# Start-up of the first unit: three weight chunks enter the matmul unmasked, with the mask and the identity applied after the matmul; chunk order and eviction split reworked

A Trainium2 kernel in raw Bass, reviewed for correctness before it was run.

## The reference

~~~python
import numpy as np
import jax
import jax.numpy as jnp
def _softmax(x, axis=-1):
    return jax.nn.softmax(x, axis=axis)
def _gelu(x):
    return jax.nn.gelu(x, approximate=True)
def _silu(x):
    return jax.nn.silu(x)
def _sigmoid(x):
    return jax.nn.sigmoid(x)
def _layernorm(x, axis=-1, eps=1e-05):
    m = jnp.mean(x, axis=axis, keepdims=True)
    v = jnp.var(x, axis=axis, keepdims=True)
    return (x - m) / jnp.sqrt(v + eps)
def _scatter_add(tgt, idx, src, axis=0):
    return tgt.at[idx].add(src)
def _segment_sum(src, seg, n):
    return jax.ops.segment_sum(src, seg, n)
kernel_name = 'mk_cond_resid_d1_seqx_r2_b8e4bc'
def setup_inputs(seed: int=0):
    np.random.seed(seed)
    _w = jnp.asarray
    def _rec_inputs():
        import jax
        import jax.numpy as jnp
        _rk = jax.random.key(seed)
        x = 7.22e-05 + 1 * jax.random.normal(jax.random.fold_in(_rk, 1), (128, 128, 512), jnp.float32)
        _lenS = 128 - jax.random.randint(jax.random.fold_in(_rk, 7), (128,), 0, max(1, 128 // 4) + 1, jnp.int32)
        _lenS2 = 128 - jax.random.randint(jax.random.fold_in(_rk, 8), (128,), 0, max(1, 128 // 4) + 1, jnp.int32)
        cond_8 = jax.random.uniform(jax.random.fold_in(_rk, 11), (128, 8), jnp.float32, 0.0, 0.999837)
        return (x, cond_8)
    x, cond_8 = _rec_inputs()
    def _L0_cond_setup():
        import jax, jax.numpy as jnp
        import numpy as np
        key = jax.random.key(seed)
        k1, k2, k3, k4, k5 = jax.random.split(key, 5)
        B, N, T, O, G = (32, 128, 512, 512, 8)
        x = jax.random.normal(k1, (B, N, T), dtype=jnp.float32)
        y = jax.random.uniform(k2, (B, G), dtype=jnp.float32)
        weight = jax.random.normal(k3, (G, O, T), dtype=jnp.float32) * (1.0 / np.sqrt(T))
        mask = jax.random.uniform(k4, (O, T), dtype=jnp.float32)
        bias = jax.random.normal(k5, (O,), dtype=jnp.float32)
        return {'x': x, 'y': y, 'weight': weight, 'mask': mask, 'bias': bias}
    _L0_cond_all = _L0_cond_setup()
    _L0_cond_in = {k: v for k, v in _L0_cond_all.items() if k in ('weight', 'mask', 'bias')}
    del _L0_cond_all
    return {'x': x, 'cond_8': cond_8, 'L0_cond_weight': _L0_cond_in['weight'], 'L0_cond_mask': _L0_cond_in['mask'], 'L0_cond_bias': _L0_cond_in['bias']}
def reference(x, cond_8, L0_cond_weight, L0_cond_mask, L0_cond_bias):
    import jax
    import jax.numpy as jnp
    def _L0_cond_ref(x, y, weight, mask, bias):
        import jax, jax.numpy as jnp
        import numpy as np
        masked_w = weight * mask[None, :, :]
        w_bot = jnp.einsum('bg,got->bot', y, masked_w)
        return jnp.einsum('bnt,bot->bno', x, w_bot) + bias
    x = x + _L0_cond_ref(x, cond_8, L0_cond_weight, L0_cond_mask, L0_cond_bias)
    return x
_drawn_inputs = setup_inputs
def setup_inputs(seed=0):
    import zlib
    import numpy as np
    out = dict(_drawn_inputs(seed))
    spreads = {}
    factors = {}
    for name, (base, spread) in spreads.items():
        noise = np.random.default_rng([zlib.crc32(name.encode()), seed]).standard_normal(out[name].shape)
        drawn = base * np.exp(spread * noise) if base else spread * noise
        out[name] = jnp.asarray(drawn.astype(out[name].dtype))
    for name, factor in factors.items():
        out[name] = (out[name] * factor).astype(out[name].dtype)
    return out
~~~

## The kernel before

This version passed the check below.

~~~python
import concourse.bass as bass
from concourse import mybir
from contextlib import ExitStack
P = 128
NB, NN, NT, NO, NG = 128, 128, 512, 512, 8
W = 32
SL = 256
SLICES = NO // SL
WINDOWS = NB // W
KT = NT // P
UNITS = WINDOWS * SLICES
GB = 2
GROUPS = W // GB
STEPS = UNITS * GROUPS
CO = 16
CS = SL // CO
BURSTS = UNITS * CS
TR = 32
TO = TR // NG
TILES = P // TR
BANK = 512
BANKS = 8
assert CS == GROUPS
XRING = 10
MASKN = 2
OUTB = 6
WARM = 7
HALF = CS // 2
EARLY = GROUPS // 2
PIECES = [(0, _g, 0, HALF) for _g in range(EARLY)] + [(0, _g, HALF, CS) for _g in range(EARLY)]
PIECES += [(0, _g, 0, CS) for _g in range(EARLY, GROUPS)]
PIECES += [(_u, _g, 0, CS) for _u in range(1, UNITS) for _g in range(GROUPS)]
LAST = len(PIECES) - 1
DONE_WITH = {(_u, _g): _m for _m, (_u, _g, _, _) in enumerate(PIECES)}
def bursts_before(m):
    if m < EARLY:
        return {2: (8, 9), 4: (10, 11), 6: (12, 13), 7: (14, 15)}.get(m, ())
    n = m - EARLY
    if n == 0:
        return (CS,)
    return () if n % 2 else tuple(b for b in (n + CS - 1, n + CS) if b < BURSTS)
AHEAD = {1, 3, 5, 7, 8, 10, 12, 14}
OWN_X = 2 * EARLY + GROUPS - EARLY
X_LEAD = 4
TAKEN = [(_b, _j) for _b in range(HALF) for _j in range(TILES)]
for _m in range(LAST + 1):
    TAKEN += [(_b, _j) for _b in bursts_before(_m) for _j in range(TILES)] + [(_m, None)]
TAKEN.append((LAST + 1, None))
BANK_OF = {_key: _i for _i, _key in enumerate(TAKEN)}
def on_vector(b, j):
    return j == 3 or j == 1 and b >= BY_VECTOR
def parts_of(b):
    if b % CS < CS - 1 and b != HALF - 1:
        return tuple((j, 0, GROUPS) for j in range(TILES))
    return tuple((j, at, at + GROUPS // 2) for at in (0, GROUPS // 2) for j in range(TILES))
BY_VECTOR = 2
DONE, _count = {}, [0, 0]
for _b in range(BURSTS):
    for _j, _, _g in parts_of(_b):
        _count[on_vector(_b, _j)] += 1
        DONE[_b, _j, _g] = _count[on_vector(_b, _j)]
LAST_UNIT = (WINDOWS - 1) * GROUPS
LOAD_W_AT = {LAST_UNIT - GROUPS + 14 + _c: _c for _c in range(0, CS, 2)}
def cond_resid_kernel(nc: bass.Bass, x, xn, w, mask, bias, yblk, eye, out):
    fp32 = mybir.dt.float32
    bf16 = mybir.dt.bfloat16
    ALU = mybir.AluOpType
    ACT = mybir.ActivationFunctionType
    ctx = ExitStack()
    with ctx:
        def sb(name, shape, dt):
            return ctx.enter_context(nc.sbuf_tensor(name, shape, dt))
        def sem(name):
            return ctx.enter_context(nc.semaphore(name))
        wbot = sb("wbot", [P, CS * GROUPS * KT * GB * CO], fp32)
        sums = wbot[:, :].rearrange("p (i q k h o) -> p i q k h o", i=CS, q=GROUPS, k=KT, h=GB)
        wm = sb("wm", [P, CS, NT], fp32)
        xs = sb("xs", [P, XRING, GB, KT, NN], fp32)
        staged = sb("staged", [P, OUTB, BANK], fp32)
        mask_sb = sb("mask_sb", [P, MASKN, NT], fp32)
        bias_sb = sb("bias_sb", [P, NO], fp32)
        y_sb = sb("y_sb", [P, WINDOWS, W * TO], fp32)
        eye_sb = sb("eye_sb", [P, P // CO + 1, P], bf16)
        ones_sb = eye_sb[:, P // CO, :]
        first_mask = xs[:, 2:2 + CS // 2, :, :, :].rearrange("p a b k n -> p (a b) (k n)")
        zeros = staged[:, 0, :].bitcast(bf16)
        ps = [ctx.enter_context(nc.psum_tensor(f"ps{i}", [P, BANK], fp32)) for i in range(BANKS)]
        s_zeros = sem("s_zeros")
        s_y = sem("s_y")
        s_y_rest = sem("s_y_rest")
        s_blank = sem("s_blank")
        s_eye = sem("s_eye")
        s_bias = sem("s_bias")
        s_w = [sem(f"s_w{i}") for i in range(CS)]
        s_mask = [sem(f"s_mask{i}") for i in range(CS)]
        s_mul_v = sem("s_mul_v")
        s_mul_p = sem("s_mul_p")
        s_x = [sem(f"s_x{i}") for i in range(XRING)]
        s_xn = [sem(f"s_xn{i}") for i in range(OUTB)]
        s_xb = sem("s_xb")
        s_s1 = sem("s_s1")
        s_ev_v = sem("s_ev_v")
        s_ev_a = sem("s_ev_a")
        s_s2 = sem("s_s2")
        s_o = sem("s_o")
        s_out = [sem(f"s_out{i}") for i in range(OUTB)]
        block = ctx.enter_context(nc.Block())
        def tile_ready(eng, b, j):
            eng.wait_ge(s_s1, b * TILES + j + 1)
            if b >= CS:
                u, c = divmod(b, CS)
                eng.wait_ge(s_s2, DONE_WITH[u - 1, c] + 1)
        def tile_place(b, j, first, end):
            u, c = divmod(b, CS)
            o = slice(j * TO, (j + 1) * TO)
            if u % 2:
                return sums[:, first:end, c, :, :, o].rearrange("p g k h o -> p (k h) g o")
            return sums[:, c, first:end, :, :, o].rearrange("p g k h o -> p (k h) g o")
        def tile_sums(b, j, first, end):
            return ps[BANK_OF[b, j] % BANKS][:, :].rearrange("p (a g o) -> p a g o", g=GROUPS, o=TO)[:, :, first:end, :]
        def tile_evicted(eng, b, j, end):
            eng.wait_ge(s_ev_v if on_vector(b, j) else s_ev_a, DONE[b, j, end])
        def masked(eng, s, c):
            if s == 0 and c < BY_VECTOR:
                eng.wait_ge(s_mul_v, c + 1)
            else:
                eng.wait_ge(s_mul_p, s * CS + c + 1 - BY_VECTOR)
        def multiply_mask(eng, s, c):
            lead = LEAD[c] if s == 0 else c - c % 2
            eng.wait_ge(s_w[lead], 16 * (s + 1))
            eng.wait_ge(s_mask[lead], 16 * (s + 1))
            by = first_mask[:, c, :] if s == 0 else mask_sb[:, c % MASKN, :]
            return eng.tensor_tensor(wm[:, c, :], wm[:, c, :], by, ALU.mult)
        def rows_of(array, m):
            u, g, c, end = PIECES[m]
            return array[u * GROUPS + g, :, c * CO * GB:end * CO * GB]
        def staged_of(m):
            u, g, c, end = PIECES[m]
            return staged[:, m % OUTB, 0:(end - c) * CO * GB]
        def stored(eng, m):
            eng.wait_ge(s_out[m % OUTB], 16 * (m // OUTB + 1))
        @block.sync
        def _(eng):
            def load_w(s, c, count):
                if s:
                    eng.wait_ge(s_s1, ((WINDOWS * s - 1) * CS + c + count) * TILES)
                eng.dma_start(wm[:, c:c + count, :], w[s, :, c:c + count, :]).then_inc(s_w[c], 16)
                if s:
                    if c >= MASKN:
                        masked(eng, s, c - 1)
                    eng.dma_start(mask_sb[:, 0:count, :], mask[s, :, c:c + count, :]).then_inc(s_mask[c], 16)
                elif c:
                    eng.dma_start(first_mask[:, c:c + count, :], mask[s, :, c:c + count, :]).then_inc(s_mask[c], 16)
            def load_x(n):
                if n >= XRING:
                    eng.wait_ge(s_s2, DONE_WITH[divmod(n - XRING, GROUPS)] + 1)
                elif n >= 2:
                    masked(eng, 0, n * 2 - 3)
                u, g = divmod(n, GROUPS)
                eng.dma_start(xs[:, n % XRING, :, :, :], x[u % WINDOWS * GROUPS + g]).then_inc(s_x[n % XRING], 16)
            def load_xn(m):
                stored(eng, m - OUTB)
                eng.dma_start(staged_of(m), rows_of(xn, m)).then_inc(s_xn[m % OUTB], 16)
            for c in range(HALF):
                load_w(0, c, 1)
            load_x(0)
            load_x(1)
            load_w(0, 8, 2)
            load_x(2)
            load_x(3)
            load_w(0, 10, 2)
            load_x(4)
            load_x(5)
            load_w(0, 12, 2)
            load_x(6)
            load_w(0, 14, 2)
            for n in range(7, XRING):
                load_x(n)
            for n in range(XRING, STEPS):
                load_x(n)
                if n in LOAD_W_AT:
                    load_w(1, LOAD_W_AT[n], 2)
                m = DONE_WITH[divmod(n - XRING, GROUPS)] + X_LEAD
                if m >= OWN_X:
                    load_xn(m)
            for m in range(DONE_WITH[divmod(STEPS - 1 - XRING, GROUPS)] + X_LEAD + 1, LAST + 1):
                load_xn(m)
        @block.scalar
        def _(eng):
            def evict(b):
                for j, first, end in parts_of(b):
                    if not on_vector(b, j):
                        tile_ready(eng, b, j)
                        eng.activation(tile_place(b, j, first, end), tile_sums(b, j, first, end),
                                       ACT.Copy).then_inc(s_ev_a, 1)
            def store_out(m):
                eng.wait_ge(s_o, m + 1)
                eng.dma_start(rows_of(out, m), staged_of(m)).then_inc(s_out[m % OUTB], 16)
            def store_last():
                for h in range(GB):
                    eng.wait_ge(s_o, LAST + h + 1)
                    eng.dma_start(out[STEPS - 1, :, h * SL:(h + 1) * SL],
                                  staged[:, LAST % OUTB, h * SL:(h + 1) * SL]).then_inc(s_out[LAST % OUTB], 16)
            eng.dma_start(y_sb[:, 0, :], yblk[0]).then_inc(s_y, 16)
            eng.dma_start(first_mask[:, 0, :], mask[0, :, 0, :]).then_inc(s_mask[0], 16)
            eng.wait_ge(s_blank, 1)
            for j in range(TILES):
                eng.dma_start(eye_sb[j * TR:j * TR + TO, :, :].rearrange("p v t -> p (v t)").bitcast(fp32),
                              eye[j]).then_inc(s_eye, 16)
            for b in range(HALF):
                evict(b)
                if b == HALF - 2:
                    eng.dma_start(bias_sb[:, :], bass.AP(tensor=bias.tensor, offset=bias.offset,
                                                         ap=[[0, P], [1, NO]])).then_inc(s_bias, 16)
            kept = 0
            for m in range(LAST + 1):
                if m == 5:
                    eng.dma_start(y_sb[:, 1:WINDOWS, :],
                                  yblk[1:WINDOWS].rearrange("w p c -> p w c")).then_inc(s_y_rest, 16)
                for i, b in enumerate(bursts_before(m)):
                    evict(b)
                    if i == 0:
                        for t in range(kept, m):
                            store_out(t)
                        kept = m
                if m - kept >= 2:
                    for t in range(kept, m):
                        store_out(t)
                    kept = m
            for t in range(kept, LAST):
                store_out(t)
            store_last()
            for i in range(OUTB):
                count = len(range(i, LAST + 1, OUTB)) + (GB - 1 if i == LAST % OUTB else 0)
                eng.wait_ge(s_out[i], 16 * count)
        @block.gpsimd
        def _(eng):
            eng.memset(eye_sb[:, :, :].rearrange("p v t -> p (v t)").bitcast(fp32), 0.0).then_inc(s_blank, 1)
            for s in range(SLICES):
                for c in range(CS):
                    if s or c >= BY_VECTOR:
                        multiply_mask(eng, s, c).then_inc(s_mul_p, 1)
        @block.vector
        def _(eng):
            def evict(b):
                for j, first, end in parts_of(b):
                    if on_vector(b, j):
                        tile_ready(eng, b, j)
                        eng.tensor_copy(tile_place(b, j, first, end), tile_sums(b, j, first, end)).then_inc(s_ev_v, 1)
            def bias_of(m):
                u, g, c, end = PIECES[m]
                o = u // WINDOWS * SL + c * CO
                width = (end - c) * CO
                return bias_sb[:, o:o + width].unsqueeze(1).to_broadcast([P, GB, width])
            def by_batch(at):
                return at.rearrange("p (b o) -> p b o", b=GB)
            def add_bias_to_x(m):
                slot = m % OUTB
                eng.wait_ge(s_xn[slot], 16 * len(range(m, OWN_X - 1, -OUTB)))
                eng.tensor_tensor(by_batch(staged_of(m)), by_batch(staged_of(m)), bias_of(m), ALU.add).then_inc(s_xb, 1)
            def add_sums(m):
                if m == 0:
                    eng.wait_ge(s_bias, 16)
                if m >= OWN_X:
                    eng.wait_ge(s_xb, m - OWN_X + 1)
                elif m >= OUTB:
                    stored(eng, m - OUTB)
                if m < LAST:
                    eng.wait_ge(s_s2, m + 1)
                    at = by_batch(staged_of(m))
                    total = ps[BANK_OF[m, None] % BANKS][:, 0:staged_of(m).shape[1]]
                    eng.tensor_tensor(at, by_batch(total), at if m >= OWN_X else bias_of(m), ALU.add).then_inc(s_o, 1)
                    return
                for h in range(GB):
                    at = staged_of(m)[:, h * SL:(h + 1) * SL]
                    eng.wait_ge(s_s2, m + h + 1)
                    eng.tensor_tensor(at, ps[BANK_OF[m + h, None] % BANKS][:, 0:SL], at, ALU.add).then_inc(s_o, 1)
            eng.memset(staged[:, 0, :], 0.0).then_inc(s_zeros, 1)
            for c in range(BY_VECTOR):
                multiply_mask(eng, 0, c).then_inc(s_mul_v, 1)
            for b in range(HALF):
                evict(b)
            for m in range(LAST + 1):
                for b in bursts_before(m):
                    evict(b)
                if OWN_X <= m + 2 <= LAST:
                    add_bias_to_x(m + 2)
                add_sums(m)
        @block.tensor
        def _(eng):
            def room(key):
                i = BANK_OF[key]
                if i >= BANKS:
                    b, j = TAKEN[i - BANKS]
                    if j is None:
                        eng.wait_ge(s_o, b + 1)
                    else:
                        tile_evicted(eng, b, j, GROUPS)
                return ps[i % BANKS]
            def burst(b):
                u, c = divmod(b, CS)
                s, win = divmod(u, WINDOWS)
                own = s * SL // P + c * CO // P
                rows = [slice(j * TR, (j + 1) * TR) for j in range(TILES)]
                bank = [ps[BANK_OF[b, j] % BANKS] for j in range(TILES)]
                ahead, behind = b in AHEAD, u == 0 and b not in AHEAD
                others = [k for k in range(KT) if k != own]
                def add_x():
                    if b == 0:
                        eng.wait_ge(s_eye, 16 * TILES)
                    for j in range(TILES):
                        if ahead:
                            room((b, j))
                        ins = eng.matmul(bank[j][:, own * P:(own + 1) * P], eye_sb[rows[j], c % (P // CO), :],
                                         ones_sb[rows[j], :], start=ahead, stop=behind)
                        if behind:
                            ins.then_inc(s_s1, 1)
                if b == 0:
                    eng.wait_ge(s_y, 16)
                if b == CS:
                    eng.wait_ge(s_y_rest, 16)
                if win == 0:
                    masked(eng, s, c)
                if ahead:
                    add_x()
                for k in [own] + others if ahead else others + [own]:
                    for j in range(TILES):
                        if not ahead and k == others[0]:
                            room((b, j))
                        ins = eng.matmul(bank[j][:, k * P:(k + 1) * P], wm[rows[j], c, k * P:(k + 1) * P],
                                         y_sb[rows[j], win, :], start=not (ahead and k == own),
                                         stop=not (behind and k == own))
                        if not behind and k == (others[-1] if ahead else own):
                            ins.then_inc(s_s1, 1)
                if behind:
                    add_x()
            def piece(m):
                u, g, c, end = PIECES[m]
                n = u * GROUPS + g
                width = (end - c) * CO
                eng.wait_ge(s_x[n % XRING], 16 * (n // XRING + 1))
                if g in (0, EARLY):
                    for j in range(TILES):
                        tile_evicted(eng, u * CS + end - 1, j, g + EARLY)
                bank = room((m, None))
                for h in range(GB):
                    if m == LAST and h:
                        bank = room((m + h, None))
                    at_h = 0 if m == LAST else h * width
                    for k in range(KT):
                        at = sums[:, g, c:end, k, h, :] if u % 2 else sums[:, c:end, g, k, h, :]
                        ins = eng.matmul(bank[:, at_h:at_h + width], xs[:, n % XRING, h, k, :], at,
                                         start=(k == 0), stop=(k == KT - 1))
                    if m == LAST or h == GB - 1:
                        ins.then_inc(s_s2, 1)
            eng.wait_ge(s_zeros, 1)
            for _ in range(WARM):
                eng.matmul(ps[BANKS - 1][:, :], zeros[:, 0:P], zeros[:, 0:BANK], start=True, stop=True)
            for b in range(HALF):
                burst(b)
            for m in range(LAST + 1):
                for b in bursts_before(m):
                    burst(b)
                piece(m)
LEAD = {_c: _c if _c < HALF else _c - _c % 2 for _c in range(CS)}
def kernel(x, cond_8, L0_cond_weight, L0_cond_mask, L0_cond_bias):
    import numpy as np
    import concourse.bacc as bacc
    from concourse.bass_utils import run_bass_kernel_spmd
    fp32 = mybir.dt.float32
    nc = bacc.Bacc("TRN2", target_bir_lowering=False, num_devices=1, dynamic_dma_scratch_size=64)
    y = np.asarray(cond_8).T
    a = {
        "x": np.asarray(x).reshape(NB // GB, GB, NN, KT, P).transpose(0, 4, 1, 3, 2),
        "xn": np.asarray(x).reshape(NB // GB, GB, NN, SLICES, SL).transpose(3, 0, 2, 1, 4).reshape(STEPS, NN, GB * SL),
        "w": np.asarray(L0_cond_weight).reshape(NG, SLICES, CS, CO, NT).transpose(1, 3, 0, 2, 4)
        .reshape(SLICES, P, CS, NT),
        "mask": np.broadcast_to(np.asarray(L0_cond_mask).reshape(SLICES, CS, CO, 1, NT).transpose(0, 2, 3, 1, 4),
                                (SLICES, CO, NG, CS, NT)).reshape(SLICES, P, CS, NT),
        "bias": np.asarray(L0_cond_bias),
    }
    blocks = np.zeros((WINDOWS, CO, NG, GB, GROUPS, TO), y.dtype)
    for o in range(CO):
        blocks[:, o, :, :, :, o % TO] = y.reshape(NG, WINDOWS, GROUPS, GB).transpose(1, 0, 3, 2)
    a["yblk"] = blocks.reshape(WINDOWS, P, W * TO)
    eye = np.zeros((TILES, TO, P // CO + 1, P), np.uint16)
    for j in range(TILES):
        for o in range(TO):
            eye[j, o, P // CO, o::TO] = 0x3F80
            for v in range(P // CO):
                eye[j, o, v, v * CO + j * TO + o] = 0x3F80
    a["eye"] = eye.reshape(TILES, TO, (P // CO + 1) * P).view(np.float32)
    arrays, aps = {}, {}
    for name, v in a.items():
        arrays[f"in_{name}"] = v = np.ascontiguousarray(v)
        aps[name] = nc.dram_tensor(f"in_{name}", v.shape, mybir.dt.from_np(v.dtype), kind="ExternalInput").ap()
    out = nc.dram_tensor("out", (STEPS, NN, GB * SL), fp32, kind="ExternalOutput").ap()
    cond_resid_kernel(nc, aps["x"], aps["xn"], aps["w"], aps["mask"], aps["bias"], aps["yblk"], aps["eye"], out)
    r = run_bass_kernel_spmd(nc, [arrays], core_ids=[0])
    got = r.results[0]["out"].reshape(SLICES, NB // GB, NN, GB, SL)
    full = np.ascontiguousarray(got.transpose(1, 3, 2, 0, 4)).reshape(NB, NN, NO)
    first = got[0, :EARLY].reshape(EARLY, NN, 2, GB, SL // 2).transpose(0, 3, 1, 2, 4)
    full[:EARLY * GB, :, :SL] = first.reshape(EARLY * GB, NN, SL)
    return full
~~~

## The change

The first bursts no longer wait for the weight-times-mask product. Chunks 0, 2 and 4 go through TensorE as soon as their weights land. VectorE multiplies their sums by a transposed mask while evicting them, and GpSimd adds the identity term that carries the residual. Their ordinary masks arrive later through `mask_sb`, so that `wm` is masked before unit 1 uses those chunks. All mask products are now on GpSimd, those of slice 0 in the order `MASKED`.

~~~diff
--- before.py
+++ after.py
@@ -38,31 +38,34 @@
     n = m - EARLY
     if n == 0:
         return (CS,)
     return () if n % 2 else tuple(b for b in (n + CS - 1, n + CS) if b < BURSTS)
-AHEAD = {1, 3, 5, 7, 8, 10, 12, 14}
+AHEAD = {7, 8, 10, 12, 14}
 OWN_X = 2 * EARLY + GROUPS - EARLY
 X_LEAD = 4
 TAKEN = [(_b, _j) for _b in range(HALF) for _j in range(TILES)]
 for _m in range(LAST + 1):
     TAKEN += [(_b, _j) for _b in bursts_before(_m) for _j in range(TILES)] + [(_m, None)]
 TAKEN.append((LAST + 1, None))
 BANK_OF = {_key: _i for _i, _key in enumerate(TAKEN)}
+BARE = (0, 2, 4)
+MASKED = tuple(_c for _c in range(CS) if _c not in BARE) + BARE
 def on_vector(b, j):
-    return j == 3 or j == 1 and b >= BY_VECTOR
+    if b < BARE[-1] + 2:
+        return b in BARE
+    return j % 2 == 1
 def parts_of(b):
     if b % CS < CS - 1 and b != HALF - 1:
         return tuple((j, 0, GROUPS) for j in range(TILES))
     return tuple((j, at, at + GROUPS // 2) for at in (0, GROUPS // 2) for j in range(TILES))
-BY_VECTOR = 2
 DONE, _count = {}, [0, 0]
 for _b in range(BURSTS):
     for _j, _, _g in parts_of(_b):
         _count[on_vector(_b, _j)] += 1
         DONE[_b, _j, _g] = _count[on_vector(_b, _j)]
 LAST_UNIT = (WINDOWS - 1) * GROUPS
 LOAD_W_AT = {LAST_UNIT - GROUPS + 14 + _c: _c for _c in range(0, CS, 2)}
-def cond_resid_kernel(nc: bass.Bass, x, xn, w, mask, bias, yblk, eye, out):
+def cond_resid_kernel(nc: bass.Bass, x, xn, w, mask, mask_t, bias, yblk, eye, out):
     fp32 = mybir.dt.float32
     bf16 = mybir.dt.bfloat16
     ALU = mybir.AluOpType
     ACT = mybir.ActivationFunctionType
@@ -82,8 +85,11 @@
         y_sb = sb("y_sb", [P, WINDOWS, W * TO], fp32)
         eye_sb = sb("eye_sb", [P, P // CO + 1, P], bf16)
         ones_sb = eye_sb[:, P // CO, :]
         first_mask = xs[:, 2:2 + CS // 2, :, :, :].rearrange("p a b k n -> p (a b) (k n)")
+        BT = len(BARE) * CO
+        mask_t_sb = first_mask[:, 0, 0:KT * GB * BT].rearrange("p (a o) -> p a o", o=BT)
+        one_sb = first_mask[:, 0, KT * GB * BT:KT * GB * BT + BT // 2].bitcast(bf16)
         zeros = staged[:, 0, :].bitcast(bf16)
         ps = [ctx.enter_context(nc.psum_tensor(f"ps{i}", [P, BANK], fp32)) for i in range(BANKS)]
         s_zeros = sem("s_zeros")
         s_y = sem("s_y")
@@ -92,10 +98,12 @@
         s_eye = sem("s_eye")
         s_bias = sem("s_bias")
         s_w = [sem(f"s_w{i}") for i in range(CS)]
         s_mask = [sem(f"s_mask{i}") for i in range(CS)]
-        s_mul_v = sem("s_mul_v")
-        s_mul_p = sem("s_mul_p")
+        s_mul = sem("s_mul")
+        s_mask_t = sem("s_mask_t")
+        s_one = sem("s_one")
+        s_late = [sem(f"s_late{c}") for c in BARE]
         s_x = [sem(f"s_x{i}") for i in range(XRING)]
         s_xn = [sem(f"s_xn{i}") for i in range(OUTB)]
         s_xb = sem("s_xb")
         s_s1 = sem("s_s1")
@@ -120,17 +128,19 @@
             return ps[BANK_OF[b, j] % BANKS][:, :].rearrange("p (a g o) -> p a g o", g=GROUPS, o=TO)[:, :, first:end, :]
         def tile_evicted(eng, b, j, end):
             eng.wait_ge(s_ev_v if on_vector(b, j) else s_ev_a, DONE[b, j, end])
         def masked(eng, s, c):
-            if s == 0 and c < BY_VECTOR:
-                eng.wait_ge(s_mul_v, c + 1)
-            else:
-                eng.wait_ge(s_mul_p, s * CS + c + 1 - BY_VECTOR)
+            eng.wait_ge(s_mul, len(MASKED) + c + 1 if s else MASKED.index(c) + 1)
         def multiply_mask(eng, s, c):
             lead = LEAD[c] if s == 0 else c - c % 2
             eng.wait_ge(s_w[lead], 16 * (s + 1))
-            eng.wait_ge(s_mask[lead], 16 * (s + 1))
-            by = first_mask[:, c, :] if s == 0 else mask_sb[:, c % MASKN, :]
+            if s == 0 and c in BARE:
+                eng.wait_ge(s_late[BARE.index(c)], 16)
+                eng.wait_ge(s_s1, (c + 1) * TILES)
+                by = mask_sb[:, BARE.index(c) % MASKN, :]
+            else:
+                eng.wait_ge(s_mask[lead], 16 * (1 if lead in BARE else s + 1))
+                by = first_mask[:, c, :] if s == 0 else mask_sb[:, c % MASKN, :]
             return eng.tensor_tensor(wm[:, c, :], wm[:, c, :], by, ALU.mult)
         def rows_of(array, m):
             u, g, c, end = PIECES[m]
             return array[u * GROUPS + g, :, c * CO * GB:end * CO * GB]
@@ -145,20 +155,25 @@
                 if s:
                     eng.wait_ge(s_s1, ((WINDOWS * s - 1) * CS + c + count) * TILES)
                 eng.dma_start(wm[:, c:c + count, :], w[s, :, c:c + count, :]).then_inc(s_w[c], 16)
                 if s:
-                    if c >= MASKN:
-                        masked(eng, s, c - 1)
+                    masked(eng, *((s, c - 1) if c >= MASKN else (s - 1, MASKED[-1])))
                     eng.dma_start(mask_sb[:, 0:count, :], mask[s, :, c:c + count, :]).then_inc(s_mask[c], 16)
-                elif c:
+                elif c > 1 and c not in BARE:
                     eng.dma_start(first_mask[:, c:c + count, :], mask[s, :, c:c + count, :]).then_inc(s_mask[c], 16)
             def load_x(n):
                 if n >= XRING:
                     eng.wait_ge(s_s2, DONE_WITH[divmod(n - XRING, GROUPS)] + 1)
                 elif n >= 2:
                     masked(eng, 0, n * 2 - 3)
+                    if n == 2:
+                        eng.wait_ge(s_one, len(BARE))
                 u, g = divmod(n, GROUPS)
                 eng.dma_start(xs[:, n % XRING, :, :, :], x[u % WINDOWS * GROUPS + g]).then_inc(s_x[n % XRING], 16)
+            def load_late(i):
+                if i >= MASKN:
+                    masked(eng, 0, BARE[i - MASKN])
+                eng.dma_start(mask_sb[:, i % MASKN, :], mask[0, :, BARE[i], :]).then_inc(s_late[i], 16)
             def load_xn(m):
                 stored(eng, m - OUTB)
                 eng.dma_start(staged_of(m), rows_of(xn, m)).then_inc(s_xn[m % OUTB], 16)
             for c in range(HALF):
@@ -173,10 +188,14 @@
             load_x(5)
             load_w(0, 12, 2)
             load_x(6)
             load_w(0, 14, 2)
-            for n in range(7, XRING):
-                load_x(n)
+            load_x(7)
+            load_late(0)
+            load_late(1)
+            load_x(8)
+            load_x(9)
+            load_late(2)
             for n in range(XRING, STEPS):
                 load_x(n)
                 if n in LOAD_W_AT:
                     load_w(1, LOAD_W_AT[n], 2)
@@ -201,9 +220,10 @@
                     eng.wait_ge(s_o, LAST + h + 1)
                     eng.dma_start(out[STEPS - 1, :, h * SL:(h + 1) * SL],
                                   staged[:, LAST % OUTB, h * SL:(h + 1) * SL]).then_inc(s_out[LAST % OUTB], 16)
             eng.dma_start(y_sb[:, 0, :], yblk[0]).then_inc(s_y, 16)
-            eng.dma_start(first_mask[:, 0, :], mask[0, :, 0, :]).then_inc(s_mask[0], 16)
+            eng.dma_start(first_mask[:, 0, 0:KT * GB * BT + BT // 2], mask_t).then_inc(s_mask_t, 16)
+            eng.dma_start(first_mask[:, 1, :], mask[0, :, 1, :]).then_inc(s_mask[1], 16)
             eng.wait_ge(s_blank, 1)
             for j in range(TILES):
                 eng.dma_start(eye_sb[j * TR:j * TR + TO, :, :].rearrange("p v t -> p (v t)").bitcast(fp32),
                               eye[j]).then_inc(s_eye, 16)
@@ -235,19 +255,37 @@
                 eng.wait_ge(s_out[i], 16 * count)
         @block.gpsimd
         def _(eng):
             eng.memset(eye_sb[:, :, :].rearrange("p v t -> p (v t)").bitcast(fp32), 0.0).then_inc(s_blank, 1)
-            for s in range(SLICES):
+            def add_one(b):
+                at = sums[:, b, :, 0, :, :]
+                o = BARE.index(b) * CO
+                eng.wait_ge(s_ev_v, DONE[b, TILES - 1, GROUPS])
+                eng.tensor_tensor(at, at, one_sb[:, o:o + CO].unsqueeze(1).unsqueeze(1).to_broadcast([P, GROUPS, GB, CO]),
+                                  ALU.add).then_inc(s_one, 1)
+            for c in MASKED:
+                multiply_mask(eng, 0, c).then_inc(s_mul, 1)
+                if c - 3 in BARE:
+                    add_one(c - 3)
+            for s in range(1, SLICES):
                 for c in range(CS):
-                    if s or c >= BY_VECTOR:
-                        multiply_mask(eng, s, c).then_inc(s_mul_p, 1)
+                    multiply_mask(eng, s, c).then_inc(s_mul, 1)
         @block.vector
         def _(eng):
             def evict(b):
                 for j, first, end in parts_of(b):
                     if on_vector(b, j):
                         tile_ready(eng, b, j)
-                        eng.tensor_copy(tile_place(b, j, first, end), tile_sums(b, j, first, end)).then_inc(s_ev_v, 1)
+                        if b in BARE:
+                            o = BARE.index(b) * CO + j * TO
+                            by = mask_t_sb[:, :, o:o + TO].unsqueeze(2).to_broadcast([P, KT * GB, GROUPS, TO])
+                            if b == BARE[0]:
+                                eng.wait_ge(s_mask_t, 16)
+                            eng.tensor_tensor(tile_place(b, j, first, end), tile_sums(b, j, first, end), by,
+                                              ALU.mult).then_inc(s_ev_v, 1)
+                        else:
+                            eng.tensor_copy(tile_place(b, j, first, end),
+                                            tile_sums(b, j, first, end)).then_inc(s_ev_v, 1)
             def bias_of(m):
                 u, g, c, end = PIECES[m]
                 o = u // WINDOWS * SL + c * CO
                 width = (end - c) * CO
@@ -275,10 +313,8 @@
                     at = staged_of(m)[:, h * SL:(h + 1) * SL]
                     eng.wait_ge(s_s2, m + h + 1)
                     eng.tensor_tensor(at, ps[BANK_OF[m + h, None] % BANKS][:, 0:SL], at, ALU.add).then_inc(s_o, 1)
             eng.memset(staged[:, 0, :], 0.0).then_inc(s_zeros, 1)
-            for c in range(BY_VECTOR):
-                multiply_mask(eng, 0, c).then_inc(s_mul_v, 1)
             for b in range(HALF):
                 evict(b)
             for m in range(LAST + 1):
                 for b in bursts_before(m):
@@ -302,12 +338,12 @@
                 s, win = divmod(u, WINDOWS)
                 own = s * SL // P + c * CO // P
                 rows = [slice(j * TR, (j + 1) * TR) for j in range(TILES)]
                 bank = [ps[BANK_OF[b, j] % BANKS] for j in range(TILES)]
-                ahead, behind = b in AHEAD, u == 0 and b not in AHEAD
+                ahead, behind = b in AHEAD, u == 0 and b not in AHEAD and b not in BARE
                 others = [k for k in range(KT) if k != own]
                 def add_x():
-                    if b == 0:
+                    if b == 1:
                         eng.wait_ge(s_eye, 16 * TILES)
                     for j in range(TILES):
                         if ahead:
                             room((b, j))
@@ -318,9 +354,11 @@
                 if b == 0:
                     eng.wait_ge(s_y, 16)
                 if b == CS:
                     eng.wait_ge(s_y_rest, 16)
-                if win == 0:
+                if b in BARE:
+                    eng.wait_ge(s_w[c], 16)
+                elif win == 0 or u == 1 and c in BARE:
                     masked(eng, s, c)
                 if ahead:
                     add_x()
                 for k in [own] + others if ahead else others + [own]:
@@ -341,8 +379,10 @@
                 eng.wait_ge(s_x[n % XRING], 16 * (n // XRING + 1))
                 if g in (0, EARLY):
                     for j in range(TILES):
                         tile_evicted(eng, u * CS + end - 1, j, g + EARLY)
+                if m == 0:
+                    eng.wait_ge(s_one, len(BARE))
                 bank = room((m, None))
                 for h in range(GB):
                     if m == LAST and h:
                         bank = room((m + h, None))
@@ -378,8 +418,15 @@
         "mask": np.broadcast_to(np.asarray(L0_cond_mask).reshape(SLICES, CS, CO, 1, NT).transpose(0, 2, 3, 1, 4),
                                 (SLICES, CO, NG, CS, NT)).reshape(SLICES, P, CS, NT),
         "bias": np.asarray(L0_cond_bias),
     }
+    bare = [c * CO + o for c in BARE for o in range(CO)]
+    mask_t = np.broadcast_to(np.asarray(L0_cond_mask)[bare].reshape(len(bare), KT, 1, P).transpose(3, 1, 2, 0),
+                             (P, KT, GB, len(bare))).reshape(P, KT * GB * len(bare))
+    one = np.zeros((P, len(bare)), np.uint16)
+    for i, o in enumerate(bare):
+        one[o, i] = 0x3F80
+    a["mask_t"] = np.concatenate([mask_t, one.view(np.float32)], axis=1)
     blocks = np.zeros((WINDOWS, CO, NG, GB, GROUPS, TO), y.dtype)
     for o in range(CO):
         blocks[:, o, :, :, :, o % TO] = y.reshape(NG, WINDOWS, GROUPS, GB).transpose(1, 0, 3, 2)
     a["yblk"] = blocks.reshape(WINDOWS, P, W * TO)
@@ -394,9 +441,9 @@
     for name, v in a.items():
         arrays[f"in_{name}"] = v = np.ascontiguousarray(v)
         aps[name] = nc.dram_tensor(f"in_{name}", v.shape, mybir.dt.from_np(v.dtype), kind="ExternalInput").ap()
     out = nc.dram_tensor("out", (STEPS, NN, GB * SL), fp32, kind="ExternalOutput").ap()
-    cond_resid_kernel(nc, aps["x"], aps["xn"], aps["w"], aps["mask"], aps["bias"], aps["yblk"], aps["eye"], out)
+    cond_resid_kernel(nc, aps["x"], aps["xn"], aps["w"], aps["mask"], aps["mask_t"], aps["bias"], aps["yblk"], aps["eye"], out)
     r = run_bass_kernel_spmd(nc, [arrays], core_ids=[0])
     got = r.results[0]["out"].reshape(SLICES, NB // GB, NN, GB, SL)
     full = np.ascontiguousarray(got.transpose(1, 3, 2, 0, 4)).reshape(NB, NN, NO)
     first = got[0, :EARLY].reshape(EARLY, NN, 2, GB, SL // 2).transpose(0, 3, 1, 2, 4)
~~~

## The check

The check is the build for the chip, then a run in the instruction-level simulator with its race detector on. The run must end, and the outputs must be finite and agree with the reference within bounds. The ways it can end:

A. it passes
B. a data race: two accesses to the same memory (SBUF, PSUM or DRAM) that nothing orders, a PSUM bank conflict among them
C. a semaphore race: a wait that different increments can meet, or an increment or clear that is not ordered with a wait and can change what the wait sees
D. deadlock or hang: instructions wait on each other for ever, whether the build finds the cycle, the simulator stops, or the run times out
E. NaN or inf turns up in an output or on the way
F. wrong values: finite, but they differ from the reference by more than the check allows
G. a read of memory that was never written or still holds another tile's data, or an access out of bounds
H. the build refuses the kernel: no space, an operand or instruction that the hardware rules do not allow, or a check of the builder such as low-precision accumulation
I. the chip stops the program with an error

## The review, before the run

**Slot 2 of `xs` (highest risk).** `first_mask[:, 0, 0:408]` now holds `mask_t` (384 words) and the bf16 identity (24 words). The writer is the ScalarE-queue DMA on `s_mask_t`.
- VectorE waits `s_mask_t` at burst 0. GpSimd reads `one_sb` only after `s_ev_v` reaches `DONE[b, 3, 16]`, which is 4, 8 and 12, so it inherits that wait.
- `load_x(2)` overwrites rows 0 and 1. It waits `s_mul >= 1` for row 1 and `s_one >= 3`. The third `add_one` has waited `s_ev_v >= 12`, so all VectorE reads are also over.
- Slots 3 to 9 wait on odd chunks 3, 5, ..., 15, whose `MASKED.index` also covers the even row of the slot. Rows 2 and 4 are never written or read.

**`wm` chunks 0, 2, 4.** TensorE waits `s_w[c] >= 16`. GpSimd masks the chunk in place after `s_s1 >= (c + 1) * TILES` (4, 12, 20), when that burst has finished reading. Bursts 16, 18 and 20 wait for `s_mul` 14, 15 and 16 through `u == 1 and c in BARE`. Units 2 and 3 follow in queue order.

**`mask_sb`.** Late loads 0 and 1 fill slots 0 and 1. Load 2 reuses slot 0 after `masked(eng, 0, 0)`, which is `s_mul >= 14`. The slice 1 load at `c = 0` waits `masked(0, 4)`, which is 16. Each late load has its own semaphore.

**Counts.** `s_mask[0]`, `[2]` and `[4]` get nothing in slice 0, so slice 1 waits 16 there. `s_mask[6]` and the even ones from 8 get 32 and are waited at 32. Even `s_w` reach 32. `s_mul` has one producer, with 16 increments per slice. A bare burst is neither `ahead` nor `behind`, so its `own` matmuls give exactly four `s_s1` increments.

**`sums`.** `add_one` rewrites `sums[:, b, :, 0]` after all four VectorE tiles. Piece 0 waits `s_one >= 3`; later pieces are in TensorE order, and the unit 1 eviction inherits this through `s_s2`. The scalar and vector counts at burst 7 still cover bursts 0 to 6, because `DONE` is rebuilt from the new `on_vector`.

**Deadlock.**
- GpSimd runs 1, 3, add 0, 5, add 2, 6, 7, add 4. Each add needs a burst whose own needs come earlier in that list; burst 3 needs only `s_mul >= 2` and the eviction of burst 1, and burst 4 needs only its weights and the eviction of burst 2.
- The sync queue blocks at `load_x(2)` with all eight first weights and masks 3, 5, 6 and 7 already issued; mask 1 and `mask_t` are on the other queue.
- Late loads 0 and 1 are issued before `load_x(8)`, and load 2 before `load_x(10)`, the first load that waits on a piece. Burst 20 therefore gets its `s_mul` 16.

**PSUM.** Bursts 1, 3 and 5 become `behind`. In each bank the `own` start comes after the other starts, and the identity follows it directly. The Trainium skill ("PSUM — Partial Sum Buffer") says a starting matmul clears the bits of its whole bank in the quadrants it writes, and this order respects that. `room` and `tile_evicted` share the new engine split. The `s_eye` wait moved to burst 1, the first caller of `add_x`.

**Layout and numerics.** Bank columns are (k, h), g, o. `mask_t` is (k, h, bare channel) at partition `t % 128`, sliced at `BARE.index(b) * CO + j * TO`, so factor and sum agree. All bare channels lie below 128, so `own` is 0, and `one[o, i]` sets the right diagonal. Units after 0 take x through `xn`, as before.

**Operand rules.** The new multiply has one PSUM input and three free dimensions per operand. The add is SBUF only.

**Least trusted place.** The `add_one` instruction mixes fp32 with a bitcast, doubly broadcast bf16 operand on GpSimd. Its pattern has three free dimensions and its offset is aligned, so no stated rule refuses it.

Chances: A 90%, B 3%, C 1%, D 1%, E 0.5%, F 2%, G 0.5%, H 1.5%, I 0.5%.

Forecast: A

## The result

The version passed the check. It also gave the right result on a Trainium2 chip.

## An earlier try

An earlier version of this change gave wrong values:

~~~text
output 0 (128, 128, 512): relative error 1.503e-01 (under 2e-2 is asked for); farthest at (34, 90, 64): 6.467557907104492 for 0.9242892265319824
~~~

From that version to this one:

~~~diff
--- before.py
+++ after.py
@@ -48,7 +48,7 @@
 TAKEN.append((LAST + 1, None))
 BANK_OF = {_key: _i for _i, _key in enumerate(TAKEN)}
 BARE = (0, 2, 4)
-MASKED = tuple(_c for _c in range(CS) if _c not in BARE)
+MASKED = tuple(_c for _c in range(CS) if _c not in BARE) + BARE
 def on_vector(b, j):
     if b < BARE[-1] + 2:
         return b in BARE
@@ -102,6 +102,7 @@
         s_mul = sem("s_mul")
         s_mask_t = sem("s_mask_t")
         s_one = sem("s_one")
+        s_late = [sem(f"s_late{c}") for c in BARE]
         s_x = [sem(f"s_x{i}") for i in range(XRING)]
         s_xn = [sem(f"s_xn{i}") for i in range(OUTB)]
         s_xb = sem("s_xb")
@@ -132,8 +133,13 @@
         def multiply_mask(eng, s, c):
             lead = LEAD[c] if s == 0 else c - c % 2
             eng.wait_ge(s_w[lead], 16 * (s + 1))
-            eng.wait_ge(s_mask[lead], 16 * (1 if lead in BARE else s + 1))
-            by = first_mask[:, c, :] if s == 0 else mask_sb[:, c % MASKN, :]
+            if s == 0 and c in BARE:
+                eng.wait_ge(s_late[BARE.index(c)], 16)
+                eng.wait_ge(s_s1, (c + 1) * TILES)
+                by = mask_sb[:, BARE.index(c) % MASKN, :]
+            else:
+                eng.wait_ge(s_mask[lead], 16 * (1 if lead in BARE else s + 1))
+                by = first_mask[:, c, :] if s == 0 else mask_sb[:, c % MASKN, :]
             return eng.tensor_tensor(wm[:, c, :], wm[:, c, :], by, ALU.mult)
         def rows_of(array, m):
             u, g, c, end = PIECES[m]
@@ -150,8 +156,7 @@
                     eng.wait_ge(s_s1, ((WINDOWS * s - 1) * CS + c + count) * TILES)
                 eng.dma_start(wm[:, c:c + count, :], w[s, :, c:c + count, :]).then_inc(s_w[c], 16)
                 if s:
-                    if c >= MASKN:
-                        masked(eng, s, c - 1)
+                    masked(eng, *((s, c - 1) if c >= MASKN else (s - 1, MASKED[-1])))
                     eng.dma_start(mask_sb[:, 0:count, :], mask[s, :, c:c + count, :]).then_inc(s_mask[c], 16)
                 elif c > 1 and c not in BARE:
                     eng.dma_start(first_mask[:, c:c + count, :], mask[s, :, c:c + count, :]).then_inc(s_mask[c], 16)
@@ -164,6 +169,10 @@
                         eng.wait_ge(s_one, len(BARE))
                 u, g = divmod(n, GROUPS)
                 eng.dma_start(xs[:, n % XRING, :, :, :], x[u % WINDOWS * GROUPS + g]).then_inc(s_x[n % XRING], 16)
+            def load_late(i):
+                if i >= MASKN:
+                    masked(eng, 0, BARE[i - MASKN])
+                eng.dma_start(mask_sb[:, i % MASKN, :], mask[0, :, BARE[i], :]).then_inc(s_late[i], 16)
             def load_xn(m):
                 stored(eng, m - OUTB)
                 eng.dma_start(staged_of(m), rows_of(xn, m)).then_inc(s_xn[m % OUTB], 16)
@@ -180,8 +189,12 @@
             load_w(0, 12, 2)
             load_x(6)
             load_w(0, 14, 2)
-            for n in range(7, XRING):
-                load_x(n)
+            load_x(7)
+            load_late(0)
+            load_late(1)
+            load_x(8)
+            load_x(9)
+            load_late(2)
             for n in range(XRING, STEPS):
                 load_x(n)
                 if n in LOAD_W_AT:
@@ -344,7 +357,7 @@
                     eng.wait_ge(s_y_rest, 16)
                 if b in BARE:
                     eng.wait_ge(s_w[c], 16)
-                elif win == 0:
+                elif win == 0 or u == 1 and c in BARE:
                     masked(eng, s, c)
                 if ahead:
                     add_x()
~~~

## Why

The change rests on one identity. The mask does not depend on the group index, so multiplying the finished group sum by the mask equals multiplying each weight first, apart from rounding. Unit 0 can therefore use chunks 0, 2 and 4 unmasked and correct the sums at eviction. Later units of slice 0 read the same `wm` chunks but evict with a plain copy, so each of these chunks of `wm` must be masked before they read it.

**The earlier try decides this point.** Its `MASKED` left out `BARE`, so chunks 0, 2 and 4 of `wm` stayed raw for all of slice 0. Units 1 to 3 then used raw weights for 48 of 512 channels in 96 of 128 batches, about 7% of the output. The farthest element, (34, 90, 64), fits: batch 34 lies in window 1, and channel 64 is the first of chunk 4. The inputs give expected variances of about 0.89 for the wrong part and 2.9 for a whole output. If the relative error is a ratio of norms, that predicts about 0.147; the tool printed 1.503e-01.

**Late masking.** `+ BARE` adds three products, numbers 14, 15 and 16 on `s_mul`. `elif win == 0 or u == 1 and c in BARE:` makes bursts 16, 18 and 20 wait for them. Without that clause TensorE could read a chunk while GpSimd rewrites it (not run). Units 2 and 3 follow in TensorE order.

Two other waits in this area are already implied. GpSimd's `eng.wait_ge(s_s1, (c + 1) * TILES)` follows `add_one(4)`, which waits for the eviction of burst 4. The slice 1 mask load at `c = 0` follows a wait for `s_s1` at 200. That wait covers burst 20, which itself waited for `s_mul` at 16.

**Slot 2 of `xs`.** It holds the transposed mask and the small identity until `load_x(2)` overwrites them. `masked(eng, 0, 1)` covers only row 1 and is met at `s_mul` 1. `eng.wait_ge(s_one, len(BARE))` covers row 0: the third add waited for `s_ev_v` at 12, so VectorE has finished with the mask, and the add itself has finished with the identity. Dropping this wait would let x land on operands still to be read (not run).

**Identity before piece 0.** The eviction of burst 7 implies `s_mul` at 5, but `add_one(4)` comes after that product in GpSimd's order. Only the `s_one` wait in `piece` keeps piece 0 from reading chunk 4 without its diagonal (not run).

**`mask_sb`.** The third late load reuses slot 0 after `masked(eng, 0, BARE[i - MASKN])`, which is `s_mul` at 14. Each late load has its own semaphore. In slice 0 nothing increments `s_mask[0]`, `[2]` or `[4]`, so slice 1 must wait there for 16. Waiting for 32 would stall GpSimd, since those semaphores get only one load's increment (not run).

**Progress.** Late loads 0 and 1 are issued before `load_x(8)`, and load 2 before `load_x(10)`, the first x load to wait on a piece. No late mask therefore waits on a burst that needs it.

**PSUM.** In a `behind` burst the `own` matmul starts after the other starts in its bank, and the identity matmul is the next one into that bank. The Trainium skill ("PSUM — Partial Sum Buffer") says a starting matmul clears the written-bits of its bank in the quadrants it writes, so a start into that bank placed between those two would lose the partial sum.

**Not settled.** The repair added the late loads, products and waits together, and no run separates them. No timing is shown, so whether the earlier start saves time is unknown.

## On a chip

The chip gave the right result, so the values are confirmed there. A simulator pass alone does not show how unordered engines would fall in time on silicon; the Trainium skill ("Trainium Architecture — The Big Picture") says engines run in parallel and synchronise only through semaphores, so safety under other timings rests on the waits in the code. How many chip runs were made is not shown.

## The review in hindsight

The forecast was right. The deciding step was the paragraph on `wm`: "Bursts 16, 18 and 20 wait for `s_mul` 14, 15 and 16 through `u == 1 and c in BARE`." That is the place where the earlier try went wrong, and the review closed it with semaphore values rather than with the look of the code.

The slot 2 argument was equally well grounded. It separated row 1, covered by `s_mul`, from row 0, covered by `s_one`, and traced the latter back to `s_ev_v` at 12. The deadlock check listed GpSimd's order and placed the late loads among the x loads, which is what progress depends on.

The place named as least trusted, the mixed fp32 and bf16 add on GpSimd, built and gave right values. The paragraph on `wm` gave the order of the accesses but did not say why the later masking is needed for the numbers: later units evict without the mask. The forecast did not depend on this.

## What to carry to other kernels

When an operation is moved from a stored operand to its result for the first use only, list every later reader of that operand. The earlier try corrected unit 0 and left three more units reading raw weights. An error confined to particular channels and batches can be mapped back to a chunk and a unit, as (34, 90, 64) was here. When the missing step is added late, check both that it waits for the first readers and that the next readers wait for it.
